# A change to a kernel

A Trainium2 kernel in raw Bass for eight cores. Each change is traced through the code before it is run; then its result is given, and at the end why.

## The inputs

The reference program's inputs, by name, type and shape, before any split over the cores:

~~~text
L0_attn_x: float32 [8, 2048, 1024]
L0_attn_Wq: float32 [1024, 1024]
L0_attn_Wk: float32 [1024, 1024]
L0_attn_Wv: float32 [1024, 1024]
L0_attn_Wo: float32 [1024, 1024]
L0_attn_Wd: float32 [1, 1024]
L0_attn_bd: float32 [1]
L0_attn_out_scale: float32 [1]
L0_ffn_kernel: float32 [1024, 1024]
L0_ffn_bias: float32 [1024]
L0_ffn_a: float32 [1024, 16]
L0_ffn_b: float32 [16, 1024]
L1_attn_W_write: float32 [1024, 1024]
L1_attn_W_read: float32 [1024, 1024]
L1_attn_decay: float32 []
L1_attn_log_alpha: float32 []
L1_ffn_W1: float32 [4096, 1024]
L1_ffn_b1: float32 [4096]
L1_ffn_W2: float32 [1024, 4096]
L1_ffn_b2: float32 [1024]
~~~

## The kernel

This version passes the check below. Parts that the changes do not touch are left out, as marked.

~~~python
import numpy as np
import ml_dtypes
import concourse.bass as bass
import concourse.mybir as mybir
from concourse.bass_utils import run_bass_kernel_spmd
F32 = mybir.dt.float32
BF16 = mybir.dt.bfloat16
FP8 = mybir.dt.float8e4
AF = mybir.ActivationFunctionType
ALU = mybir.AluOpType
AX = mybir.AxisListType
D = 1024
T = 2048
NC8 = 8
NT = 4
TS = 512
NCH = 16
DFF = 4096
NF = 32
CH = 2064
PAD = 16
NEG = -1.0e30
MAGIC = 12582912.0
QUN = 2.0 ** -9
EPS_LN = 1.0e-5
EPS_BN = 1.0e-5
EPS_LD = 1.0e-8
S_RX, S_CT, S_B1, S_IN = 0, 16, 80, 112
S_N = 128
class Waits:
    def __init__(self, eng):
        self.eng, self.had = eng, {}
    def wait_ge(self, sem, value):
        if value > self.had.get(sem.name, 0):
            self.had[sem.name] = value
            self.eng.wait_ge(sem, value)
SCORE0 = [(j, i) for j in range(NT) for i in range(4 * j, NCH)]
SCORE1 = [(j, i) for j in range(NT) for i in range(4 * j + 4)]
KA = 5
V0_STEPS = [(0, 0), (1, 0), (0, 1), (1, 1)] + [(c, hf) for c in range(2, NCH) for hf in range(2)]
V0_AT = {g: n + 1 for n, g in enumerate(V0_STEPS)}
S0_AT = {g: n + 1 for n, g in enumerate(SCORE0)}
S1_AT = {g: n + 1 for n, g in enumerate(SCORE1)}
MASK_TRI = {n: 1 + sum(i - 4 * j < 4 for j, i in SCORE0[:n]) for n, (j, i) in enumerate(SCORE0) if i - 4 * j < 4}
PASSES = [(0, 0, 0), (0, 1, 4), (1, 1, 0), (1, 0, 0)]
def ffn1_steps(lo):
    out = []
    for n in range(lo, 7):
        out += [("p1", n)] + ([("r12", n - 1), ("p7", n - 1)] if n > lo else []) + [("side", 2 * n), ("p5", n), ("p2", n)]
        out += ([("p4", n - 1)] if n > lo else []) + [("side", 2 * n + 1), ("p6", n), ("p3", n)]
    out += [("p1", 7), ("r12", 6), ("p7", 6), ("side", 14), ("p5", 7), ("p6", 7), ("p4", 6), ("side", 15)]
    return out + [("p2", 7), ("p7", 7), ("side", 16), ("p3", 7), ("r12", 7), ("side", 17), ("p4", 7)]
F1_STEPS = ffn1_steps(0)
F1_EIGHT = [f for n in range(4) for f in (n, n + 8)]
W7_STEPS = [g for g in F1_STEPS if g[0] in ("p1", "p2", "p3", "p4", "p5", "p6", "p7")]
W7_AT = {g: k + 1 for k, g in enumerate(W7_STEPS)}
W7_ACT = {g: k + 1 for k, g in enumerate(g for g in W7_STEPS if g[0] in ("p1", "p5", "p6", "p4"))}
W7_DVE = {g: k + 1 for k, g in enumerate(g for g in W7_STEPS if g[0] in ("p7", "p2", "p3"))}
GP_ORDER = (4, 5, 6, 7, 0, 1, 2, 3)
GP_AT = {ec: n + 1 for n, ec in enumerate(GP_ORDER)}
KERN_AT = {("p7", 5): (0, 1), ("p2", 6): (2,), ("p3", 6): (3,), ("p7", 6): (4, 5), ("p3", 7): (6, 7)}
W7_SUMS = ("T1", "S1", "S2", "T2", "S4", "T3", "S3", "T4")
W7_WHAT = {"p1": ("A11", "B11"), "p2": ("A12", "B21"), "p3": ("S4", "B22"), "p4": ("A22", "T4"),
# ... lines 64 to 68 left out
def count_ffn1():
    m = k = p = r = 0
    for e, (_, _, lo) in enumerate(PASSES):
        for f in F1_EIGHT if lo else ():
            for th in range(2):
                m, r = m + 1, r + 1
# ... lines 75 to 99 left out
HS_ORDER = [(0, s) for s in ("S1", "S2", "S3", "S4")] + [(u + 1, F2_NEXT[k]) for u, k in F2_STEPS if k in F2_NEXT and u < 3]
HS_AT = {g: n + 1 for n, g in enumerate(HS_ORDER)}
HS_READ = {"S1": "Y5", "S2": "X6", "S3": "X7", "S4": "Y3"}
UNIT_SLOT = [0, 1, 2, 3] * 4 + [0, 1, 2, 3, 6, 7] * 2 + [0, 1, 2, 3] + [4, 5, 3, 8] * 8
UNIT_FILL = [UNIT_SLOT[:u + 1].count(UNIT_SLOT[u]) for u in range(64)]
UNIT_PRIOR = [max((v for v in range(u) if UNIT_SLOT[v] == UNIT_SLOT[u]), default=None) for u in range(64)]
W1_RULE = {"S1": ("A21", "+", "A22"), "S2": ("S1", "-", "A11"), "S4": ("A12", "-", "S2"), "S3": ("A11", "-", "A21")}
W2_RULE = {"T1": ("B12", "-", "B11"), "T2": ("B22", "-", "T1"), "T4": ("B21", "-", "T2"), "T3": ("B22", "-", "B12")}
SUMS = {("w1", 0): [(s, k) for k in range(4) for s in ("S1", "S2", "S4", "S3")],
# ... lines 109 to 111 left out
SUM_UNIT = {("w1", 0): 0, ("w2", 0): 16, ("w1", 1): 32, ("w2", 1): 48}
def build_nc():
    nc = bass.Bass("TRN2", target_bir_lowering=False)
    ctx = []
    def din(name, shape, dt=F32):
        return nc.dram_tensor(name, shape, dt, kind="ExternalInput").ap()
# ... lines 118 to 120 left out
    Wv = din("Wv", [D, D])
    WoT = din("WoT", [D, D])
# ... lines 123 to 136 left out
    out = nc.dram_tensor("out", [T, D], F32, kind="ExternalOutput").ap()
    res_d = nc.dram_tensor("res_d", [T, D], F32, kind="Internal").ap()
    w1_d = nc.dram_tensor("w1_d", [128, 28672], FP8, kind="Internal").ap()
    w2_d = nc.dram_tensor("w2_d", [128, 28672], FP8, kind="Internal").ap()
    bnc = nc.dram_tensor("bnc", [1, 16], F32, kind="Internal").ap()
    def held_until_end(cm):
        h = cm.__enter__()
        ctx.append(cm)
        return h
    def sb(name, shape, dt):
        return held_until_end(nc.sbuf_tensor(name, shape, dt))
    def sem(name):
        return held_until_end(nc.semaphore(name))
    def sems(name, n):
        return [sem(f"{name}{k}") for k in range(n)]
    XN = sb("XN", [128, NC8 * CH], BF16)
    V = sb("V", [128, NCH * 1024], BF16)
    R = [sb(f"R{k}", [128, 8192], BF16) for k in range(6)]
    P = sb("P", [128, NCH * 512], BF16)
    XR = sb("XR", [128, 4096], F32)
    ident = sb("identS", [128, 128], BF16)
    MC = sb("MC", [128, 1024], F32)
    MS, CV = MC[:, 0:512], MC[:, 512:1024]
# ... lines 160 to 164 left out
    pb = [held_until_end(nc.psum_tensor(f"pb{k}", [128, 512], F32)) for k in range(8)]
# ... lines 166 to 168 left out
    PF = P.ap().bitcast(F32)
    ncol = [0]
    def cols(n=1):
        a = ncol[0]
        ncol[0] += n
        assert ncol[0] <= 208
        return col[:, a:a + n]
# ... lines 176 to 197 left out
    def xn(dc, t0, n):
        a = dc * CH + PAD + t0
        return XN[:, a:a + n]
    def xkey(dc, i):
        a = dc * CH + PAD - 1 + 128 * i
        return XN[:, a:a + 128]
    def xn_cols(c):
        return XN3[:, :, PAD + 128 * c:PAD + 128 * c + 128]
    def rows(w, k, n=1):
        if n == 1:
            return bass.AP(w.tensor, k * 128 * D, [[D, 128], [1, D]])
        return bass.AP(w.tensor, k * 128 * D, [[D, 128], [128 * D, n], [1, D]])
    def half_rows(w, k, a, n):
        if n == 1:
            return bass.AP(w.tensor, k * 128 * D + a, [[D, 128], [1, 512]])
        return bass.AP(w.tensor, k * 128 * D + a, [[D, 128], [128 * D, n], [1, 512]])
    def spread(w):
        return bass.AP(w.tensor, 0, [[0, 128], [1, D]])
    def wsq(r, k, a, n):
        return r[:, k * 1024 + a:k * 1024 + a + n]
    xr = [XR[:, 1024 * k:1024 * k + 1024] for k in range(4)]
# ... lines 219 to 232 left out
    DT = Rf[0][:, 2048:2560]
    b0r = Rf[0][:, 2560:3584]
    NG = R[0][:, 7168:7680]
# ... lines 236 to 240 left out
    def halves(r):
        return r.rearrange("p (h k c) -> p h k c", h=2, k=4)
    def quad(r):
        return r.rearrange("p (k c) -> p k c", k=4)
# ... lines 245 to 248 left out
    def w7_blk(g, name):
        at = {"A11": (0, 0), "A21": (0, 512), "A12": (1, 0), "A22": (1, 512), "S3": (0, 512), "T3": (0, 512)}
        if name[0] in "AB" or name in at:
            src = R[3 * (1 - g)] if name[0] in "AS" else R[3 * (1 - g) + 1]
            h, c = at.get(name) or {"B11": (0, 0), "B12": (0, 512), "B21": (1, 0), "B22": (1, 512)}[name]
            return halves(src.ap())[:, h, :, c:c + 512]
        return quad(w7_sum[g, name])
# ... lines 256 to 258 left out
    def w7_kept(step, n):
        i = {"p1": 0, "p2": 0, "p6": 1, "p3": 1, "p5": 2, "p7": 2}[step]
        return w7_tmp[0 if n % 2 == 0 else 1 if n < 4 else 2][i]
    def w7_out(step, n):
        m, hf = {"p2": (0, 0), "p3": (0, 512), "p4": (4, 0), "p7": (4, 512)}[step]
        return wsq(G if n >= 4 else Wp, n % 4 + m, hf, 512)
    def vc(c, hf):
        return V[:, c * 1024 + hf * 512:c * 1024 + hf * 512 + 512]
    def pt(i, a, n):
        return P[:, i * 512 + a:i * 512 + a + n]
# ... lines 269 to 271 left out
    def unit_place(u):
        n, blk = u % 16, u // 32
        k, i = divmod(n, 4)
        if u // 16 % 2 == 0:
            h, dc = i // 2, k + 4 * (i % 2)
            src = bass.AP(W1T.tensor, 128 * dc * DFF + 2048 * blk + 1024 * h, [[DFF, 128], [1, 1024]])
            return src, R8[5][:, 8192 * h + 1024 * dc:8192 * h + 1024 * dc + 1024]
        f = 2 * k + i % 2 + 8 * (i // 2)
        return rows(W2T, 16 * blk + f), R8[0][:, 1024 * f:1024 * f + 1024]
    def w1_piece(name, k):
        at = {"A11": 0, "A12": 1, "A21": 2, "S3": 2, "A22": 3}
        if name in at:
            return w1k[:, at[name], k, :]
        a = 4096 * {"S1": 0, "S2": 1, "S4": 2}[name] + 1024 * k
        return R8[2][:, a:a + 1024]
    def w2_piece(name, k):
        at = {"B11": (0, 0), "B12": (0, 512), "T3": (0, 512), "B21": (1, 0), "B22": (1, 512)}
        if name in at:
            h, c = at[name]
            return w2k[:, h, k, :].rearrange("p (f c) -> p f c", f=2)[:, :, c:c + 512]
        a = 4096 * {"T1": 0, "T2": 1, "T4": 2}[name] + 1024 * k
        return R8[1][:, a:a + 1024].rearrange("p (f c) -> p f c", f=2)
    Xs = XR.ap().bitcast(BF16).rearrange("p (n k c) -> p n k c", n=4, k=4)
    def x_blk(p, kh, th):
        a = PAD + TS * (2 * p + th)
        return XN3[:, 4 * kh:4 * kh + 4, a:a + TS]
# ... lines 298 to 302 left out
    def h_blk(u, th, kh):
        a = 256 * u + 128 * th
        return Hv[:, 8 * kh:8 * kh + 8, a:a + 128]
    stash = [(w1_d, 0, R8[5]), (w1_d, 16384, R8[2]), (w2_d, 0, R8[0]), (w2_d, 16384, R8[1])]
    def stash_ap(i, k):
        d, a, o = stash[i]
        n = 4096 if a == 0 else 3072
        return bass.AP(d.tensor, a + n * k, [[28672, 128], [1, n]]), o[:, n * k:n * k + n]
    d_small, d_ident, d_wd, d_b2, d_tab1, d_lora = (sem(f"d_{k}") for k in ("small", "ident", "wd", "b2", "tab1", "lora"))
    d_wvo = sems("d_wvo", 8)
    d_wol = sems("d_wol", 2)
    d_x = sems("d_x", 4)
    d_wp, d_qk = sems("d_wp", 2), sems("d_qk", 2)
    d_kn = sems("d_kn", 4)
    d_tab0, d_b0, d_thr = sem("d_tab0"), sem("d_b0"), sem("d_thr")
    d_st = sems("d_st", 4)
    d_turn = sems("d_turn", 2)
    d_res = sems("d_res", 6)
    d_ys = sems("d_ys", 6)
    d_unit = sems("d_unit", 9)
    d_yl = sems("d_yl", 8)
    d_out = sems("d_out", 8)
    d_put = sems("d_put", 4)
    d_get = sems("d_get", 4)
    m_wvo, m_turn, m_v0, m_w7, m_max, m_lora, m_gp = (sem(f"m_{k}") for k in ("wvo", "turn", "v0", "w7", "max", "lora", "gp"))
    m_s0, m_o0, m_v1, m_s1, m_pv, m_f1, m_f2 = (sem(f"m_{k}") for k in ("s0", "o0", "v1", "s1", "pv", "f1", "f2"))
    a_part, a_wvo, a_ln, a_land, a_v0, a_dec, a_w7, a_gp = (
        sem(f"a_{k}") for k in ("part", "wvo", "ln", "land", "v0", "dec", "w7", "gp"))
    a_mask, a_tab, a_tr, a_stat, a_v1, a_unit, a_keep, a_relu = (
        sem(f"a_{k}") for k in ("mask", "tab", "tr", "stat", "v1", "unit", "keep", "relu"))
    v_cst, v_part, v_wvo, v_pad, v_st, v_ag, v_nm, v_lgt, v_dec, v_ws, v_w7, v_idf, v_kq0, v_kq, v_mask, v_tab, v_p0, v_wf = (
        sem(f"v_{k}") for k in ("cst", "part", "wvo", "pad", "st", "ag", "nm", "lgt", "dec", "ws", "w7", "idf", "kq0", "kq", "mask", "tab",
                                "p0", "wf"))
    v_o0, v_ad, v_p1, v_pv, v_thr, v_unit, v_xs, v_b1, v_plus, v_hs, v_y = (
        sem(f"v_{k}") for k in ("o0", "ad", "p1", "pv", "thr", "unit", "xs", "b1", "plus", "hs", "y"))
    v_sum = {("w1", 0): sem("v_w1s0"), ("w2", 0): sem("p_w2s0"), ("w1", 1): sem("v_w1s1"), ("w2", 1): sem("v_w2s1")}
    p_b0, p_b2, p_thr = (sem(f"p_{k}") for k in ("b0", "b2", "thr"))
    def sum_done(w, blk, *which):
        name, k = which[:2]
        if which in SUMS[w, blk]:
            return v_sum[w, blk], SUMS[w, blk].index(which) + 1
        return v_unit, SUM_UNIT[w, blk] + 4 * k + 4
    def part_done(dc):
        return (v_part if dc % 2 else a_part), dc // 2 + 1
    def w7_ready(g, name):
        if name[0] in "ST":
            return v_ws, 8 * g + W7_SUMS.index(name) + 1
        return (d_qk if g else d_wp)[int(name in ("A12", "A22", "B21", "B22"))], 32
    def w7_done(g, dc, hf):
        n = 4 * g + dc % 4
        step = {(0, 0): "p2", (0, 1): "p3", (1, 0): "p4", (1, 1): "p7"}[dc // 4, hf]
        return (a_w7, W7_ACT["p4", n]) if step == "p4" else (v_w7, W7_DVE[step, n])
    def w1_ready(e, name, k, n):
        if e == 3:
            return d_get[1 if name in ("S1", "S2", "S4") else 0], 64
        if e == 0:
            return sum_done("w1", 0, name, k)
        return sum_done("w1", 1, name, k, n // 4)
    def w2_ready(e, name, k):
        if e == 3:
            return d_get[3 if name in ("T1", "T2", "T4") else 2], 64
        return sum_done("w2", PASSES[e][1], name, k)
    def turned(c):
        return d_turn[c % 2], 16 * (c // 2 + 1)
    def h_ready(e, f, th):
        return a_relu, RELU_AT[e, f, th]
    bank = {}
    def tensor(t):
        w = Waits(t)
        ring = [0]
        held = [None] * 8
        def take(name, sem, value):
            b = ring[0] % 8
            ring[0] += 1
            if held[b]:
                w.wait_ge(*held[b])
            held[b] = (sem, value)
            bank[name] = b
            return b
        def turn(c):
            b = take(("turn", c), a_land, c + 1)
            o = xna0[c % 4]
            w.wait_ge(v_nm, c + 1)
            w.wait_ge(d_ident, 16)
            for dc in range(NC8):
                i = t.transpose(pbB[b][:, dc * 128:(dc + 1) * 128], o[:, dc * 128:(dc + 1) * 128], ident[:, :])
            i.then_inc(m_turn, 1)
        def wvo_product(b, dc, hf, k, first, last):
            i = t.matmul(pb[b][:, :], wsq(R[0], k, dc * 128, 128), wsq(R[1], k, hf * 512, 512),
                         start=(k == first), stop=(k == last))
            if k == last:
                i.then_inc(m_wvo, 1)
        bs = [take(("part", dc), *part_done(dc)) for dc in range(8)]
        for k in range(KA):
            w.wait_ge(d_wvo[k], 32)
            for dc in range(8):
                wvo_product(bs[dc], dc, 1, k, 0, KA - 1)
        bs = []
        for dc in range(8):
            bs.append(take(("wvo", dc, 0), a_wvo, dc + 1))
            wvo_product(bs[dc], dc, 0, KA - 1, KA - 1, 7)
        for n in range(2):
            w.wait_ge(d_wol[n], 16)
            for dc in range(8):
                for k in (2 * n, 2 * n + 1):
                    wvo_product(bs[dc], dc, 0, k, KA - 1, 7)
        for k in range(KA, 8):
            w.wait_ge(d_wvo[k], 32)
            for dc in range(8):
                wvo_product(bs[dc], dc, 0, k, KA - 1, 7)
        for dc in range(8):
            b = take(("wvo", dc, 1), v_wvo, dc + 1)
            for k in range(KA, 8):
                wvo_product(b, dc, 1, k, KA, 7)
            if dc in (4, 6):
                turn((dc - 4) // 2)
        def v0(c, hf):
            b = take(("v0", c, hf), a_v0, V0_AT[c, hf])
            w.wait_ge(a_land, c + 1)
            for dc in range(8):
                w.wait_ge(v_wvo if hf else a_wvo, dc + 1)
                i = t.matmul(pb[b][:, :], xn(dc, 128 * c, 128), wsq(Wvo, dc, hf * 512, 512),
                             start=(dc == 0), stop=(dc == 7))
            i.then_inc(m_v0, 1)
# ... lines 427 to 430 left out
        X, Y, Z = {}, {}, {}
        for step, n in W7_STEPS:
            if step == "p1":
                X[n] = take(("w7x", n), a_w7, W7_ACT["p4", n])
                Y[n] = take(("w7y", n), v_w7, W7_DVE["p3", n])
                Z[n] = take(("w7z", n), v_w7, W7_DVE["p2", n])
            b = Z[n] if step == "p2" else Y[n] if step in ("p5", "p3") else X[n]
            if step == "p6":
# ... lines 439 to 529 left out
        def f1_product(e, b, name, n, rhs, first, last):
            for k in range(4):
                w.wait_ge(*w1_ready(e, name, k, n))
                i = t.matmul(pb[b][:, :], w1_piece(name, k)[:, 128 * n:128 * n + 128], rhs[:, k, :],
                             start=(first and k == 0), stop=(k == 3), skip_group_check=not (first and last))
            i.then_inc(m_f1, 1)
        def f1_seven(e, p, lo):
            X, Y, Z = {}, {}, {}
            for step, n in ffn1_steps(lo):
                if step == "p1":
                    X[n] = take(("f1x", e, n), a_relu, RELU_AT[e, n + 8, 0])
                    Y[n] = take(("f1y", e, n), v_plus, PLUS_AT[e, 1, n])
                    Z[n] = take(("f1z", e, n), v_plus, PLUS_AT[e, 0, n])
                    f1_product(e, X[n], "A11", n, x_blk(p, 0, 0), True, False)
                if step == "p7":
                    w.wait_ge(a_keep, KEEP_AT[e, 1, n])
                    w.wait_ge(v_xs, 4 * p + 3)
                    f1_product(e, X[n], "S3", n, Xs[:, 2], False, False)
                if step == "p5":
                    w.wait_ge(v_xs, 4 * p + 1)
                    f1_product(e, Y[n], "S1", n, Xs[:, 0], True, False)
                if step == "p2":
                    f1_product(e, Z[n], "A12", n, x_blk(p, 1, 0), True, True)
                if step == "p4":
                    w.wait_ge(v_plus, PLUS_AT[e, 2, n])
                    w.wait_ge(v_xs, 4 * p + 4)
                    f1_product(e, X[n], "A22", n, Xs[:, 3], False, True)
                if step == "p6":
                    w.wait_ge(a_keep, KEEP_AT[e, 0, n])
                    w.wait_ge(v_xs, 4 * p + 2)
                    f1_product(e, X[n], "S2", n, Xs[:, 1], False, False)
                if step == "p3":
                    w.wait_ge(a_keep, KEEP_AT[e, 2, n])
                    f1_product(e, Y[n], "S4", n, x_blk(p, 1, 1), False, True)
        def f1_eight(e, p):
            for f in F1_EIGHT:
                for th in range(2):
                    b = take(("f1", e, f, th), a_relu, RELU_AT[e, f, th])
                    for dc in range(8):
                        w.wait_ge(*w1_ready(e, "A11", dc % 4, 0))
                        a = 8192 * (f // 8) + 1024 * dc + 128 * (f % 8)
                        i = t.matmul(pb[b][:, :], R8[5][:, a:a + 128], xn(dc, TS * (2 * p + th), TS),
                                     start=(dc == 0), stop=(dc == 7))
                    i.then_inc(m_f1, 1)
        def f2(e):
            at = 28 * e
            where = {}
            for u, k in F2_STEPS:
                first, last = k in F2_OPENS, k in F2_ENDS
                x = k[0]
                if first:
                    end = "Z2" if x == "Z" else "Y3" if x == "Y" else "X4"
                    where[u, x] = take(("f2", e, u, x), v_y, at + F2_AT[u, end])
                else:
                    before = {"Y3": "Y5", "X6": "X1", "X7": "X6", "X4": "X7"}[k]
                    w.wait_ge(v_y, at + F2_AT[u, before])
                b = where[u, x]
                hn, wn = F2_WHAT[k]
                for f in range(8):
                    if hn:
                        w.wait_ge(v_hs, 16 * e + HS_AT[u, hn])
                        lhs = hs[hn][:, 128 * f:128 * f + 128]
                    else:
                        th, kh = {"X1": (0, 0), "Z2": (0, 1), "X4": (1, 1)}[k]
                        w.wait_ge(*h_ready(e, 8 * kh + f, u // 2))
                        lhs = Hv[:, 8 * kh + f, 256 * u + 128 * th:256 * u + 128 * th + 128]
                    w.wait_ge(*w2_ready(e, wn, f // 2))
                    i = t.matmul(pb[b][:, :], lhs, w2_piece(wn, f // 2)[:, f % 2, :],
                                 start=(first and f == 0), stop=(f == 7), skip_group_check=not (first and last))
                i.then_inc(m_f2, 1)
# ... lines 600 to 604 left out
    def vector(v):
        w = Waits(v)
        def ln_stats(n, buf):
            a, b = n % 2, n % 3
            w.wait_ge(v_ag, n - 1)
            v.bn_stats(st[a][:, 0:6], buf[:, 0:512]).then_inc(v_st, 1)
        def ln_stats2(n, buf):
            a, b = n % 2, n % 3
            v.bn_stats(st[a][:, 6:12], buf[:, 512:1024]).then_inc(v_st, 1)
            w.wait_ge(v_st, 2 * n + 2)
            v.bn_aggr(mv[b], st[a]).then_inc(v_ag, 1)
        def ln_norm(n, buf):
            b = n % 3
            w.wait_ge(a_ln, 2 * n + 2)
            v.tensor_scalar(xna[n % 2] if n >= NCH else xna0[n % 4], buf, mv[b][:, 0:1], rs[b], ALU.subtract, ALU.mult).then_inc(v_nm, 1)
        def ln0_a(c):
            w.wait_ge(d_x[c % 4], 16 * (c // 4 + 1))
            ln_stats(c, xr[c % 4])
            ln_stats2(c, xr[c % 4])
        def ln0_b(c):
            if c > 3:
                w.wait_ge(m_turn, c - 3)
                w.wait_ge(v_lgt, c - 3)
            ln_norm(c, xr[c % 4])
        def ln0_logit(c):
            w.wait_ge(d_wd, 16)
            w.wait_ge(v_nm, c + 1)
            w.wait_ge(v_lgt, c)
            v.scalar_tensor_tensor(wdj, xna0[c % 4], 1.0, wdr, ALU.mult, ALU.mult,
                                   accum_out=logit[:, c:c + 1]).then_inc(v_lgt, 1)
        v.memset(c_eps, EPS_LN)
        v.memset(c_eld, EPS_LD)
        v.memset(c_q, QUN)
        v.memset(c_mh, -0.5).then_inc(v_cst, 1)
        w.wait_ge(a_dec, 1)
        v.tensor_scalar_add(gam, eg, 1.0).then_inc(v_dec, 1)
        w.wait_ge(v_dec, 1)
        v.reciprocal(gam, gam).then_inc(v_dec, 1)
        for dc in range(NC8):
            v.memset(XN[:, dc * CH:dc * CH + PAD], 0.0).then_inc(v_pad, 1)
        w.wait_ge(d_small, 16)
        def wvo_sum(dc):
            w.wait_ge(m_wvo, 17 + dc)
            w.wait_ge(*part_done(dc))
            v.scalar_tensor_tensor(wsq(Wvo, dc, 512, 512), pb[bank["wvo", dc, 1]][:, :], osc, wvo_part[dc],
                                   ALU.mult, ALU.add).then_inc(v_wvo, 1)
        for dc in range(1, 8, 2):
            w.wait_ge(m_wvo, dc + 1)
            v.tensor_scalar(wvo_part[dc], pb[bank["part", dc]][:, :], osc, None, ALU.mult).then_inc(v_part, 1)
        ln0_a(0)
        ln0_a(1)
# ... lines 656 to 662 left out
        for dc in range(4, 8):
# ... lines 664 to 671 left out
        def w7_sum_made(g, name):
            x, op, y = W7_RULE[name]
            if g == 1:
                w.wait_ge(m_v0, 32)
            if g == 1 or name == "T4":
                w.wait_ge(m_turn, NCH)
            w.wait_ge(*w7_ready(g, x))
            w.wait_ge(*w7_ready(g, y))
            w.wait_ge(v_wvo, 8)
            v.tensor_tensor(w7_blk(g, name), w7_blk(g, x), w7_blk(g, y),
                            ALU.add if op == "+" else ALU.subtract).then_inc(v_ws, 1)
        def w7_plus(step, n):
            w.wait_ge(m_w7, W7_AT[step, n])
            w.wait_ge(a_w7, W7_ACT[{"p2": "p1", "p3": "p6", "p7": "p5"}[step], n])
            w.wait_ge(a_dec, 2)
            x = {"p2": "z", "p3": "y", "p7": "x"}[step]
            v.scalar_tensor_tensor(w7_out(step, n), pb[bank["w7" + x, n]][:, :], 1.0 / 32.0 if n >= 4 else alp,
                                   w7_kept(step, n), ALU.mult, ALU.add).then_inc(v_w7, 1)
        def kern_max(k):
            w.wait_ge(d_kn[k // 2], 16)
            v.reduce_max(wmx[:, k:k + 1], kqf[k // 2][:, 1024 * (k % 2):1024 * (k % 2) + 1024], axis=AX.X,
                         apply_absolute_value=True).then_inc(v_kq0, 1)
        def kern_step(k):
            w.wait_ge(v_kq0, 13)
            v.tensor_scalar(kqf[k], kqf[k], r0, MAGIC, ALU.mult, ALU.add).then_inc(v_kq, 1)
            w.wait_ge(v_kq, 2 * k + 1)
            v.tensor_scalar(kqf[k], kqf[k], -MAGIC, s0, ALU.add, ALU.mult).then_inc(v_kq, 1)
# ... lines 699 to 701 left out
        for step, n in W7_STEPS:
            if step in ("p7", "p2", "p3"):
                w7_plus(step, n)
            if (step, n) == ("p3", 0):
                w.wait_ge(v_lgt, NCH)
                v.tensor_scalar(ldt, logit, small[:, S_IN:S_IN + 1], None, ALU.add).then_inc(v_dec, 1)
                w7_sum_made(1, "T1")
            if (step, n) == ("p3", 1):
# ... lines 710 to 740 left out
        def mask_tri(n):
            if n not in MASK_TRI:
                return
            j, i = SCORE0[n]
            k = i - 4 * j
            m, wd, u0 = n % 3, 128 * (k + 1), 384 - 128 * k
            w.wait_ge(d_tab0, 32)
            w.wait_ge(v_p0, n - 2)
            v.scalar_tensor_tensor(mask[m][:, 0:wd], DT[:, u0:u0 + wd], ld[:, i:i + 1], NG[:, u0:u0 + wd],
                                   ALU.mult, ALU.add).then_inc(v_mask, 1)
# ... lines 751 to 762 left out
        todo = {g: list(s) for g, s in SUMS.items()}
        def unit_end(lag, *after):
            while begun[0] - ended[0] > lag:
                u = ended[0]
                ended[0] += 1
                w.wait_ge(a_unit, u + 1)
                for a in after:
                    w.wait_ge(*a)
                v.tensor_scalar(unit_place(u)[1], stage[UNIT_SLOT[u]], 2.0 * QUN, QUN, ALU.min, ALU.subtract,
                                saturate=False).then_inc(v_unit, 1)
        def unit_step(n, hi, *after):
            for _ in range(n):
                if begun[0] < hi:
                    begun[0] += 1
                unit_end(1, *after)
        def weight_sums(g, n, *after):
            rule, piece = (W1_RULE, w1_piece) if g[0] == "w1" else (W2_RULE, w2_piece)
            while n and todo[g] and SUM_UNIT[g] + 4 * todo[g][0][1] + 3 < ended[0]:
                name, *where = todo[g].pop(0)
                k = where[0]
                x, op, y = rule[name]
                w.wait_ge(v_unit, SUM_UNIT[g] + 4 * k + 4)
                w.wait_ge(*sum_done(*g, x, *where))
                w.wait_ge(*sum_done(*g, y, *where))
                for a in after:
                    w.wait_ge(*a)
                o, x, y = piece(name, k), piece(x, k), piece(y, k)
                if len(where) == 2:
                    o, x, y = (z[:, 512 * where[1]:512 * where[1] + 512] for z in (o, x, y))
                v.tensor_tensor(o, x, y, ALU.add if op == "+" else ALU.subtract,
                                saturate=False).then_inc(v_sum[g], 1)
                n -= 1
        def x_sum(p, n, *after):
            x, y = {1: (x_blk(p, 0, 1), x_blk(p, 0, 0)), 2: (x_blk(p, 1, 1), Xs[:, 0]),
                    3: (x_blk(p, 1, 1), x_blk(p, 0, 1)), 4: (x_blk(p, 1, 0), Xs[:, 1])}[n]
            if n % 2 == 0:
                w.wait_ge(v_xs, 4 * p + n // 2)
            for a in after:
                w.wait_ge(*a)
            v.tensor_tensor(Xs[:, n - 1], x, y, ALU.subtract).then_inc(v_xs, 1)
        for j in range(NT):
# ... lines 804 to 848 left out
            if j == 2:
                w.wait_ge(p_thr, 2)
                v.reciprocal(rq, gsr).then_inc(v_thr, 1)
                w.wait_ge(v_thr, 2)
                v.tensor_scalar(rq, rq, QUN, None, ALU.mult).then_inc(v_thr, 1)
            for m in range(4):
                if j == 2:
# ... lines 856 to 898 left out
        w.wait_ge(d_small, 16)
        v.tensor_scalar(b1h, b1h, 1.0 / QUN, None, ALU.mult).then_inc(v_b1, 1)
        def f1_plus(e, step, n):
            x, i = {"p7": ("x", 2), "p2": ("z", 0), "p3": ("y", 1)}[step]
            w.wait_ge(m_f1, F1_AT[e, step, n])
            w.wait_ge(a_keep, KEEP_AT[e, i, n])
            o = tmp[n % 2][i]
            v.tensor_tensor(o, pb[bank["f1" + x, e, n]][:, :], o, ALU.add).then_inc(v_plus, 1)
        def h_sum(e, u, name):
# ... lines 908 to 920 left out
            v.tensor_tensor(hv[name], x, y, op).then_inc(v_hs, 1)
        def f2(e, side):
            p, at = PASSES[e][0], 28 * e
            for name in ("S1", "S2", "S3", "S4"):
                h_sum(e, 0, name)
            y_at = {}
            for s, (u, k) in enumerate(F2_STEPS):
                row, hf = F2_GOES[k]
                c = 8 * p + 2 * u + row
                w.wait_ge(m_f2, at + s + 1)
                if (c, hf) in y_at:
                    w.wait_ge(v_y, y_at[c, hf])
                elif e in (0, 2):
                    w.wait_ge(d_yl[c % 8], 16 * (c // 8 + 1))
                else:
                    w.wait_ge(v_y, at)
                y = yrow[c][:, 512 * hf:512 * hf + 512]
                v.tensor_tensor(y, pb[bank["f2", e, u, k[0]]][:, :], y, ALU.add).then_inc(v_y, 1)
                y_at[c, hf] = at + s + 1
                if k in F2_NEXT and u < 3:
                    h_sum(e, u + 1, F2_NEXT[k])
                side(s)
        def f1_seven(e, lo, side):
            for step, n in ffn1_steps(lo):
                if step in ("p7", "p2", "p3"):
                    f1_plus(e, step, n)
                if step == "side":
                    side(n)
        weight_sums(("w1", 0), 16)
        f1_seven(0, 0, lambda n: None)
        read1, read2 = (m_f1, F1_END[0]), (m_f2, 28)
        def side(s):
            if s < 24 and s % 3 < 2:
                unit_step(1, 48, read1, (d_put[0], 64))
            if s == 24:
                unit_end(0, read1, (d_put[0], 64))
        f2(0, side)
        later, todo["w1", 1] = todo["w1", 1][16:], todo["w1", 1][:16]
        for q in range(8):
            weight_sums(("w1", 1), 2, read1, (d_put[0], 64), (d_put[1], 64))
            unit_step(2 - q % 2, 64, read2, (d_put[2], 64))
            weight_sums(("w2", 1), 1, read2, (d_put[2], 64), (d_put[3], 64))
        def side(n):
            if n < 12:
                unit_step(1, 64, read2, (d_put[2], 64))
            if n == 12:
                unit_end(0, read2, (d_put[2], 64))
            weight_sums(("w2", 1), 1 if n < 12 else 2, read2, (d_put[2], 64), (d_put[3], 64))
        f1_seven(1, 4, side)
        weight_sums(("w2", 1), 16, read2, (d_put[2], 64), (d_put[3], 64))
        todo["w1", 1] += later
        def side(s):
            if 1 <= s < 5:
                x_sum(1, s, (m_f1, F1_END[1]))
            elif s >= 5:
                weight_sums(("w1", 1), 1, (m_f1, F1_END[1]))
        f2(1, side)
        for e in (2, 3):
            f1_seven(e, 0, lambda n: None)
            f2(e, lambda s: None)
    def scalar(s):
        w = Waits(s)
        s.dma_start(small[:, :], small_in).then_inc(d_small, 16)
        s.dma_start(ident[:, :], ident_in).then_inc(d_ident, 16)
        def read_bank(o, name, done, scale=None):
            b = pb[bank[name]][:, :]
            i = s.copy(o, b) if scale is None else s.activation(o, b, AF.Copy, scale=scale)
            i.then_inc(done, 1)
        def ln_scale(n):
            b = n % 3
            w.wait_ge(v_ag, n + 1)
            w.wait_ge(v_cst, 1)
            s.activation(lnv[b], mv[b][:, 1:2], AF.Ln, bias=c_eps).then_inc(a_ln, 1)
            w.wait_ge(a_ln, 2 * n + 1)
            s.activation(rs[b], lnv[b], AF.Exp, scale=-0.5).then_inc(a_ln, 1)
        def land(c):
            w.wait_ge(m_turn, c + 1)
            w.wait_ge(v_pad, 8)
            s.copy(xn_cols(c), pbB[bank["turn", c]].rearrange("p (a c) -> p a c", a=NC8)).then_inc(a_land, 1)
# ... lines 1000 to 1006 left out
        for dc in range(0, 8, 2):
            w.wait_ge(m_wvo, dc + 1)
            read_bank(wvo_part[dc], ("part", dc), a_part, osc)
        for dc in range(8):
            w.wait_ge(m_wvo, 9 + dc)
            read_bank(wsq(Wvo, dc, 0, 512), ("wvo", dc, 0), a_wvo, osc)
            if dc in (2, 4):
                ln_scale((dc - 2) // 2)
# ... lines 1015 to 1043 left out
        def mask_exp(n):
# ... lines 1045 to 1052 left out
            else:
# ... lines 1054 to 1056 left out
                s.activation(mask[m], Bc, AF.Exp, bias=ldb_c[j][:, i:i + 1], scale=ld[:, i:i + 1]).then_inc(a_mask, 1)
        def gproj(j, side):
            for n, ec in enumerate(GP_ORDER):
                w.wait_ge(m_gp, 8 * j + n + 1)
                read_bank(g_sb[:, ec * 512:(ec + 1) * 512], ("gp", j, ec), a_gp)
                side(n)
# ... lines 1063 to 1066 left out
        def stat(n=1):
            for _ in range(n):
                u = stat_n[0]
                if u == 64:
                    return
                stat_n[0] += 1
                k = u % 4
                w.wait_ge(d_st[k], 16 * (u // 4 + 1))
                w.wait_ge(v_dec, 8)
                s.activation(st_slot[k], st_slot[k], AF.Abs, accum_out=wsum[:, u:u + 1]).then_inc(a_stat, 1)
        def unit_begin(n, hi):
            for _ in range(n):
                u = begun[0]
                if u == hi:
                    return
                begun[0] += 1
                buf = stage[UNIT_SLOT[u]]
                w.wait_ge(d_unit[UNIT_SLOT[u]], 16 * UNIT_FILL[u])
                w.wait_ge(v_thr, 3)
                s.activation(buf, buf, AF.Relu, bias=c_q,
                             scale=rq[:, u // 16 % 2:u // 16 % 2 + 1]).then_inc(a_unit, 1)
# ... lines 1088 to 1126 left out
        def keep(e, step, n):
            x, i = {"p1": ("x", 0), "p5": ("y", 2), "p6": ("x", 1)}[step]
            w.wait_ge(m_f1, F1_AT[e, step, n])
            before = {0: (n - 2, 0), 1: (n - 2, 1), 2: (n + 6, 1)}[i]
            if n >= PASSES[e][2] + 2:
                w.wait_ge(a_relu, RELU_AT[(e,) + before])
            elif e:
                m = 6 + n % 2
                before = {0: (m, 0), 1: (m, 1), 2: (m + 8, 1)}[i]
                w.wait_ge(a_relu, RELU_AT[(e - 1,) + before])
            s.copy(tmp[n % 2][i], pb[bank["f1" + x, e, n]][:, :]).then_inc(a_keep, 1)
        def relu(e, f, th, src):
            b = PASSES[e][1]
            w.wait_ge(v_b1, 1)
            s.activation(Hv[:, f, 512 * th:512 * th + 512], src, AF.Relu, scale=QUN ** -2,
                         bias=b1h[:, 16 * b + f:16 * b + f + 1]).then_inc(a_relu, 1)
        def f1_seven(e, side=lambda n: None):
            for step, n in ffn1_steps(PASSES[e][2]):
                if step == "side":
                    side(n)
                if step in ("p1", "p5", "p6"):
                    keep(e, step, n)
                if step == "r12":
                    w.wait_ge(v_plus, PLUS_AT[e, 1, n])
                    relu(e, n, 1, tmp[n % 2][1])
                if step == "p7":
                    w.wait_ge(v_plus, PLUS_AT[e, 2, n])
                    relu(e, n + 8, 1, tmp[n % 2][2])
                if step == "p2":
                    w.wait_ge(v_plus, PLUS_AT[e, 0, n])
                    relu(e, n, 0, tmp[n % 2][0])
                if step == "p4":
                    w.wait_ge(m_f1, F1_AT[e, "p4", n])
                    relu(e, n + 8, 0, pb[bank["f1x", e, n]][:, :])
        f1_seven(0)
        for n in range(24):
            if n % 3 < 2:
                unit_begin(1, 48)
        for q, f in enumerate(F1_EIGHT):
            for th in range(2):
                w.wait_ge(m_f1, F1_AT[1, f, th])
                relu(1, f, th, pb[bank["f1", 1, f, th]][:, :])
            unit_begin(2 - q % 2, 64)
        f1_seven(1, lambda n: unit_begin(1, 64) if n < 12 else None)
        f1_seven(2)
        f1_seven(3)
    def gpsimd(g):
        w = Waits(g)
        for k in range(8):
            g.dma_start(wsq(R[0], k, 0, 1024), rows(Wv, k)).then_inc(d_wvo[k], 16)
            if k < KA - 1:
                g.dma_start(wsq(R[1], k, 512, 512), half_rows(WoT, k, 512, 1)).then_inc(d_wvo[k], 16)
            else:
                g.dma_start(wsq(R[1], k, 0, 1024), rows(WoT, k)).then_inc(d_wvo[k], 16)
            if k == KA - 1:
                wo = R[1].rearrange("p (k c) -> p k c", k=8)
                g.dma_start(wo[:, 0:2, 0:512], half_rows(WoT, 0, 0, 2)).then_inc(d_wol[0], 16)
                g.dma_start(wo[:, 2:4, 0:512], half_rows(WoT, 2, 0, 2)).then_inc(d_wol[1], 16)
        w.wait_ge(d_x[3], 16)
        for k in range(2):
            g.dma_start(R[3][:, k * 4096:(k + 1) * 4096], rows(Ww, 4 * k, 4)).then_inc(d_wp[k], 16)
            g.dma_start(R[4][:, k * 4096:(k + 1) * 4096], rows(WrT, 4 * k, 4)).then_inc(d_wp[k], 16)
        w.wait_ge(m_wvo, 24)
        for k in range(2):
            g.dma_start(R[0][:, k * 4096:(k + 1) * 4096], rows(Wq, 4 * k, 4)).then_inc(d_qk[k], 16)
            g.dma_start(R[1][:, k * 4096:(k + 1) * 4096], rows(Wk, 4 * k, 4)).then_inc(d_qk[k], 16)
        w.wait_ge(m_w7, len(W7_STEPS))
        for q in range(4):
# ... lines 1195 to 1197 left out
        def resid_load(c):
            if c < 6:
                w.wait_ge(v_wf, 16)
            else:
                w.wait_ge(d_ys[c % 6], 16 * (c // 6))
            g.dma_start(rbuf[c], rows(x_in, c)).then_inc(d_res[c % 6], 16)
        def resid_bias(c):
            w.wait_ge(d_res[c % 6], 16 * (c // 6 + 1))
            w.wait_ge(d_b0, 16)
            g.tensor_add(rbuf[c], rbuf[c], b0r).then_inc(p_b0, 1)
# ... lines 1208 to 1211 left out
        for j in range(NT):
# ... lines 1213 to 1232 left out
            for m in range(4):
                c = 4 * j + m
                w.wait_ge(v_pv, 2 * c + 2)
                g.dma_start(rows(res_d, c), rbuf[c]).then_inc(d_ys[c % 6], 16)
                if m in (1, 2) and j < 3:
                    resid_load(c + 5)
        for n, (name, k) in enumerate(SUMS["w2", 0]):
            x, op, y = W2_RULE[name]
            w.wait_ge(v_unit, SUM_UNIT["w2", 0] + 4 * k + 4)
            w.wait_ge(*sum_done("w2", 0, x, k))
            w.wait_ge(*sum_done("w2", 0, y, k))
            g.tensor_tensor(w2_piece(name, k), w2_piece(x, k), w2_piece(y, k),
                            ALU.add if op == "+" else ALU.subtract, saturate=False).then_inc(v_sum["w2", 0], 1)
    def sync(s):
        w = Waits(s)
        def x_load(c):
            s.dma_start(xr[c % 4], rows(x_in, c)).then_inc(d_x[c % 4], 16)
        w.wait_ge(d_wvo[5], 32)
        x_load(0)
        x_load(1)
        w.wait_ge(d_wvo[7], 32)
        x_load(2)
        x_load(3)
        s.dma_start(wdr, spread(Wd)).then_inc(d_wd, 16)
        for c in range(4, NCH):
            w.wait_ge(v_nm, c - 3)
            x_load(c)
        s.dma_start(ngm, negT[:, 512:1024]).then_inc(d_tab1, 16)
        for k in range(4):
            w.wait_ge(m_w7, W7_AT["p4", 3])
            s.dma_start(kqf[k], rows(kern, 2 * k, 2)).then_inc(d_kn[k], 16)
        w.wait_ge(m_w7, len(W7_STEPS))
        s.dma_start(Rf[0][:, 1536:2560], tabF[:, 0:1024]).then_inc(d_tab0, 16)
# ... lines 1266 to 1271 left out
        def stat_load(n=1):
            for _ in range(n):
# ... lines 1274 to 1281 left out
                dc, q = divmod(u, 4)
                src = rows(W2T, u - 32)
                if u < 32:
                    src = bass.AP(W1T.tensor, 128 * dc * DFF + q * 1024, [[DFF, 128], [1, 1024]])
# ... lines 1286 to 1325 left out
        def res_load(c):
            w.wait_ge(d_ys[c % 6], 16 * (c // 6 + 1))
            if c < 8:
                for k in range(10, NCH):
                    w.wait_ge(d_ys[k % 6], 16 * (k // 6 + 1))
                w.wait_ge(v_unit, 32)
            else:
                w.wait_ge(d_out[c % 8], 32)
            s.dma_start(yrow[c], rows(res_d, c)).then_inc(d_yl[c % 8], 16)
        def stash_store(i, k):
            o, src = stash_ap(i, k)
            g = (("w1", 0), ("w2", 0))[i // 2]
            w.wait_ge(v_sum[g], 16)
            s.dma_start(o, src).then_inc(d_put[i], 16)
        def stash_load(i):
            w.wait_ge(d_put[i], 64)
            for k in range(4):
                src, o = stash_ap(i, k)
                s.dma_start(o, src).then_inc(d_get[i], 16)
# ... lines 1345 to 1354 left out
        def store(e, s_n, u, k):
            row, hf = F2_GOES[k]
            c = 8 * PASSES[e][0] + 2 * u + row
            w.wait_ge(v_y, 28 * e + s_n + 1)
            s.dma_start(bass.AP(out.tensor, c * 128 * D + 512 * hf, [[D, 128], [1, 512]]),
                        yrow[c][:, 512 * hf:512 * hf + 512]).then_inc(d_out[c % 8], 16)
        def f2_stores(e, side):
            n = {}
            for s_n, (u, k) in enumerate(F2_STEPS):
                at = (u,) + F2_GOES[k]
                n[at] = n.get(at, 0) + 1
                if n[at] == (1 if F2_GOES[k] == (1, 0) else 2):
                    store(e, s_n, u, k)
                side(s_n)
        def side(s_n):
            if s_n in (7, 13, 20):
                c = 8 + 2 * (7, 13, 20).index(s_n)
                res_load(c)
                res_load(c + 1)
# ... lines 1374 to 1419 left out
    def c(x):
        return np.ascontiguousarray(np.asarray(x, dtype=f))
# ... lines 1422 to 1457 left out
~~~

## The check

Each version is built for the chip and then run in the instruction-level simulator with its race detector on. The run must end, and the outputs must be finite and agree with the reference within bounds. A version can fail by a data race, a semaphore race, a deadlock, NaN or inf, wrong values, a read of memory that it has not written, or a refusal by the build. The simulator fills memory that was never written with NaN and refuses most reads of bytes that still belong to an earlier tile.

## Change 1, to the kernel above

~~~diff
--- before.py
+++ after.py
@@ -42,7 +42,7 @@
 S0_AT = {g: n + 1 for n, g in enumerate(SCORE0)}
 S1_AT = {g: n + 1 for n, g in enumerate(SCORE1)}
 MASK_TRI = {n: 1 + sum(i - 4 * j < 4 for j, i in SCORE0[:n]) for n, (j, i) in enumerate(SCORE0) if i - 4 * j < 4}
-PASSES = [(0, 0, 0), (0, 1, 4), (1, 1, 0), (1, 0, 0)]
+PASSES = [(0, 0, 0), (0, 1, 6), (1, 1, 0), (1, 0, 0)]
 def ffn1_steps(lo):
     out = []
     for n in range(lo, 7):
@@ -51,7 +51,7 @@
     out += [("p1", 7), ("r12", 6), ("p7", 6), ("side", 14), ("p5", 7), ("p6", 7), ("p4", 6), ("side", 15)]
     return out + [("p2", 7), ("p7", 7), ("side", 16), ("p3", 7), ("r12", 7), ("side", 17), ("p4", 7)]
 F1_STEPS = ffn1_steps(0)
-F1_EIGHT = [f for n in range(4) for f in (n, n + 8)]
+F1_EIGHT = [f for n in range(6) for f in (n, n + 8)]
 W7_STEPS = [g for g in F1_STEPS if g[0] in ("p1", "p2", "p3", "p4", "p5", "p6", "p7")]
 W7_AT = {g: k + 1 for k, g in enumerate(W7_STEPS)}
 W7_ACT = {g: k + 1 for k, g in enumerate(g for g in W7_STEPS if g[0] in ("p1", "p5", "p6", "p4"))}
@@ -310,7 +310,10 @@
         return bass.AP(d.tensor, a + n * k, [[28672, 128], [1, n]]), o[:, n * k:n * k + n]
     d_small, d_ident, d_wd, d_b2, d_tab1, d_lora = (sem(f"d_{k}") for k in ("small", "ident", "wd", "b2", "tab1", "lora"))
     d_wvo = sems("d_wvo", 8)
+    d_raw = sems("d_raw", 2)
+    v_raw = sem("v_raw")
     d_wol = sems("d_wol", 2)
+    d_wor = sem("d_wor")
     d_x = sems("d_x", 4)
     d_wp, d_qk = sems("d_wp", 2), sems("d_qk", 2)
     d_kn = sems("d_kn", 4)
@@ -342,6 +345,7 @@
         if which in SUMS[w, blk]:
             return v_sum[w, blk], SUMS[w, blk].index(which) + 1
         return v_unit, SUM_UNIT[w, blk] + 4 * k + 4
+    raw_v, raw_o = xr[2], xr[3][:, 0:512]
     def part_done(dc):
         return (v_part if dc % 2 else a_part), dc // 2 + 1
     def w7_ready(g, name):
@@ -393,23 +397,26 @@
             if k == last:
                 i.then_inc(m_wvo, 1)
         bs = [take(("part", dc), *part_done(dc)) for dc in range(8)]
-        for k in range(KA):
+        for dc in range(8):
+            w.wait_ge(v_raw, 2 if dc < 4 else 3)
+            wvo_product(bs[dc], dc, 1, 0, 0, KA - 1)
+        for k in range(1, KA):
             w.wait_ge(d_wvo[k], 32)
             for dc in range(8):
                 wvo_product(bs[dc], dc, 1, k, 0, KA - 1)
         bs = []
-        for dc in range(8):
-            bs.append(take(("wvo", dc, 0), a_wvo, dc + 1))
-            wvo_product(bs[dc], dc, 0, KA - 1, KA - 1, 7)
-        for n in range(2):
+        for n, ks in enumerate((range(0, 2), range(2, KA))):
             w.wait_ge(d_wol[n], 16)
             for dc in range(8):
-                for k in (2 * n, 2 * n + 1):
-                    wvo_product(bs[dc], dc, 0, k, KA - 1, 7)
+                if n == 0:
+                    bs.append(take(("wvo", dc, 0), a_wvo, dc + 1))
+                for k in ks:
+                    wvo_product(bs[dc], dc, 0, k, 0, 7)
         for k in range(KA, 8):
             w.wait_ge(d_wvo[k], 32)
             for dc in range(8):
-                wvo_product(bs[dc], dc, 0, k, KA - 1, 7)
+                wvo_product(bs[dc], dc, 0, k, 0, 7)
+        w.wait_ge(d_wor, 16)
         for dc in range(8):
             b = take(("wvo", dc, 1), v_wvo, dc + 1)
             for k in range(KA, 8):
@@ -636,6 +643,11 @@
         v.memset(c_eld, EPS_LD)
         v.memset(c_q, QUN)
         v.memset(c_mh, -0.5).then_inc(v_cst, 1)
+        w.wait_ge(d_raw[1], 16)
+        v.tensor_copy(wsq(R[1], 0, 512, 512), raw_o).then_inc(v_raw, 1)
+        w.wait_ge(d_raw[0], 16)
+        for q in range(2):
+            v.tensor_copy(wsq(R[0], 0, 512 * q, 512), raw_v[:, 512 * q:512 * q + 512]).then_inc(v_raw, 1)
         w.wait_ge(a_dec, 1)
         v.tensor_scalar_add(gam, eg, 1.0).then_inc(v_dec, 1)
         w.wait_ge(v_dec, 1)
@@ -956,17 +968,16 @@
                 unit_end(0, read1, (d_put[0], 64))
         f2(0, side)
         later, todo["w1", 1] = todo["w1", 1][16:], todo["w1", 1][:16]
-        for q in range(8):
-            weight_sums(("w1", 1), 2, read1, (d_put[0], 64), (d_put[1], 64))
-            unit_step(2 - q % 2, 64, read2, (d_put[2], 64))
+        for q in range(12):
+            weight_sums(("w1", 1), 2 if q < 8 else 0, read1, (d_put[0], 64), (d_put[1], 64))
+            if q < 11:
+                unit_step(2 - q % 2, 64, read2, (d_put[2], 64))
+            if q == 11:
+                unit_end(0, read2, (d_put[2], 64))
             weight_sums(("w2", 1), 1, read2, (d_put[2], 64), (d_put[3], 64))
         def side(n):
-            if n < 12:
-                unit_step(1, 64, read2, (d_put[2], 64))
-            if n == 12:
-                unit_end(0, read2, (d_put[2], 64))
-            weight_sums(("w2", 1), 1 if n < 12 else 2, read2, (d_put[2], 64), (d_put[3], 64))
-        f1_seven(1, 4, side)
+            weight_sums(("w2", 1), 1, read2, (d_put[2], 64), (d_put[3], 64))
+        f1_seven(1, 6, side)
         weight_sums(("w2", 1), 16, read2, (d_put[2], 64), (d_put[3], 64))
         todo["w1", 1] += later
         def side(s):
@@ -980,6 +991,7 @@
             f2(e, lambda s: None)
     def scalar(s):
         w = Waits(s)
+        s.dma_start(raw_o, half_rows(WoT, 0, 512, 1)).then_inc(d_raw[1], 16)
         s.dma_start(small[:, :], small_in).then_inc(d_small, 16)
         s.dma_start(ident[:, :], ident_in).then_inc(d_ident, 16)
         def read_bank(o, name, done, scale=None):
@@ -1166,22 +1178,22 @@
             for th in range(2):
                 w.wait_ge(m_f1, F1_AT[1, f, th])
                 relu(1, f, th, pb[bank["f1", 1, f, th]][:, :])
-            unit_begin(2 - q % 2, 64)
-        f1_seven(1, lambda n: unit_begin(1, 64) if n < 12 else None)
+            if q < 11:
+                unit_begin(2 - q % 2, 64)
+        f1_seven(1)
         f1_seven(2)
         f1_seven(3)
     def gpsimd(g):
         w = Waits(g)
-        for k in range(8):
+        wo = R[1].rearrange("p (k c) -> p k c", k=8)
+        for k in range(1, 8):
             g.dma_start(wsq(R[0], k, 0, 1024), rows(Wv, k)).then_inc(d_wvo[k], 16)
-            if k < KA - 1:
-                g.dma_start(wsq(R[1], k, 512, 512), half_rows(WoT, k, 512, 1)).then_inc(d_wvo[k], 16)
-            else:
-                g.dma_start(wsq(R[1], k, 0, 1024), rows(WoT, k)).then_inc(d_wvo[k], 16)
+            a = 512 if k < KA else 0
+            g.dma_start(wsq(R[1], k, a, 512), half_rows(WoT, k, a, 1)).then_inc(d_wvo[k], 16)
             if k == KA - 1:
-                wo = R[1].rearrange("p (k c) -> p k c", k=8)
                 g.dma_start(wo[:, 0:2, 0:512], half_rows(WoT, 0, 0, 2)).then_inc(d_wol[0], 16)
-                g.dma_start(wo[:, 2:4, 0:512], half_rows(WoT, 2, 0, 2)).then_inc(d_wol[1], 16)
+                g.dma_start(wo[:, 2:KA, 0:512], half_rows(WoT, 2, 0, KA - 2)).then_inc(d_wol[1], 16)
+        g.dma_start(wo[:, KA:8, 512:1024], half_rows(WoT, KA, 512, 8 - KA)).then_inc(d_wor, 16)
         w.wait_ge(d_x[3], 16)
         for k in range(2):
             g.dma_start(R[3][:, k * 4096:(k + 1) * 4096], rows(Ww, 4 * k, 4)).then_inc(d_wp[k], 16)
@@ -1247,10 +1259,12 @@
         w = Waits(s)
         def x_load(c):
             s.dma_start(xr[c % 4], rows(x_in, c)).then_inc(d_x[c % 4], 16)
+        s.dma_start(raw_v, rows(Wv, 0)).then_inc(d_raw[0], 16)
         w.wait_ge(d_wvo[5], 32)
         x_load(0)
         x_load(1)
-        w.wait_ge(d_wvo[7], 32)
+        w.wait_ge(d_wor, 16)
+        w.wait_ge(v_raw, 3)
         x_load(2)
         x_load(3)
         s.dma_start(wdr, spread(Wd)).then_inc(d_wd, 16)
~~~

### Trace

1. The diff, in order.
   - `PASSES[1]` gets `lo` 6 instead of 4, and `F1_EIGHT` grows from 8 to 12 blocks f.
   - Semaphores `d_raw[2]`, `v_raw` and `d_wor` are added.
   - `raw_v, raw_o` are fp32 places in `XR` (slots 2 and 3).
   - Tensor: the partial products for k=0 wait on `v_raw`. The left half of Wvo now starts at k=0. A wait on `d_wor` precedes the last products.
   - Vector: three `tensor_copy` casts into `R[1]` and `R[0]`. The loop over q runs 12 trips, and the `side` of pass 1 loses its unit work.
   - Scalar: one DMA into `raw_o`, and `unit_begin` stops after q=10.
   - Gpsimd: Wv and WoT loads start at k=1, with regrouped left and right halves.
   - Sync: a DMA into `raw_v`, and new waits ahead of `x_load(2)`.

2. Start-up, who writes k=0. `raw_v` (128×1024 fp32) comes from `rows(Wv, 0)` and `raw_o` (128×512) from `half_rows(WoT, 0, 512, 1)`. Both are fp32 to fp32 on SP and ACT, so no cast is asked of HWDGE, and the Trainium skill's DMA page ties casting to GpSimd. VectorE casts SBUF fp32 to bf16, which is legal. `v_raw`=1 means WoT row block 0, right half; 2 adds Wv columns 0..511; 3 adds 512..1023. Product dc reads Wv columns 128·dc, so dc 0..3 need 2 and dc 4..7 need 3. The code waits `2 if dc < 4 else 3`. This matches.

3. Can `x_load(2)` or `x_load(3)` overwrite raw data still being read? Sync waits `w.wait_ge(v_raw, 3)` first, and all three copies are then complete. `x_load(0)` and `x_load(1)` use slots 0 and 1 only. Closed.

4. Left and right halves of WoT.
   - Right half for k=1..4 comes in the k loop; left half for k=5..7 also does (`a = 512 if k < KA else 0`).
   - `d_wol[0]` covers left k=0,1. `d_wol[1]` covers left k=2..4, three blocks.
   - `d_wor` covers right k=5..7.
   - Tensor waits `d_wol[n]` for `range(0,2)` and `range(2,5)`, `d_wvo[k]` at 32 for 5..7, then `d_wor` at 16. Wv k=1..4 was waited in the partial loop, and k=0 through `v_raw`=3.
   - Each left bank starts at k==0, its first matmul, and stops at k=7. The right bank starts at KA.

   `m_wvo` still counts 8+8+8=24, as gpsimd waits. No cycle appears: the raw DMAs have no predecessor and the vector copies wait only on them.

5. Unit counts in pass 1. Vector starts with begun=ended=48. Steps per q are 2,1,2,1,…: begun is 50, 51, 53, 54, 56, 57, 59, 60, 62, 63, 64 after q=0..10, and `unit_end(0)` at q=11 ends unit 63. Scalar begins the same 16 units over q=0..10. Counts agree.

6. Seven-product part with lo=6: steps for n=6 and n=7 only. `keep` for e=1 has n < 8, so it takes the `elif` with m=6 or 7 of pass 0. Pass 2 then asks `RELU_AT` of (1, 6..7) and 14..15, which the seven-step part still provides. `count_ffn1` is partly left out, but its printed loop uses `F1_EIGHT if lo`.

7. Which weight bytes do the extra eight-product blocks read? `f1_eight` reads `R8[5]` at `8192 * (f // 8) + 1024 * dc + 128 * (f % 8)`. Before, f%8 was at most 3, columns 0..511 of each 1024-wide piece. Now f=4,12,5,13 read columns 512..767. By `unit_place`, h=1 with dc 0..3 sits at 8192+1024·dc. The name map puts A21 and S3 at the same index 2 of `w1k` (its definition is left out, yet the four 4096-wide blocks of `R8[5]` place index 2 at 8192). So f=12 and 13 with dc 0..3 read A21, columns 512..767.

8. Who writes there meanwhile? `weight_sums(("w1", 1), ...)` makes S3 = A11 − A21 in place over A21, in column halves `512 * where[1]`. The `SUMS` list for ("w1",1) is left out. Its first 16 entries must nonetheless hold half 1: `w1_ready` for n=6,7 asks for half n//4=1, and `later` is added only after `f1_seven(1, 6, side)`, whose `f1_plus` needs those products. Sixteen entries are exactly 4 names × 4 k. Hence half-1 S3 is written during q=0..7, two sums per trip, over columns 512..1023, with `after` waits of `read1` (end of pass 0) and the two `d_put` only.

9. Does anything order that write against f=12? The tensor wait is `w1_ready(e, "A11", dc % 4, 0)`, which falls to `v_unit` at most 48, already met; it says nothing of S3. Indirect order is worth running.
   - f=12 is index 9 of `F1_EIGHT`, products 18 and 19. Product 18 takes the bank of product 10, so it waits for the relu of index 5.
   - Before that relu, ACT began units 54 and 55 at q=4. If the loads wait for the slot (slots repeat every 4; `unit_load` is left out), unit 55 needs unit 51 ended, which vector does at q=2, after sums 1..6.
   - So at best sums 1..6 precede the read of f=12, and even those would hand it S3 in place of A21.
   - S1 reads A21 and must precede S3 for each k, so the fourth S3 is sum 8 or later. It is not ordered before the read.

10. Is the reverse order given, read before write? Sums 15 and 16, at q=7, follow `unit_end` of unit 57, which ACT begins at q=6 after the relu of index 6. Nothing in vector's path waits for index 9, f=12. The last S3 write and the matmul read of the same A21 columns are unordered both ways. The half-0 sums wait on `F1_END[1]` through `later`; the half-1 sums have no such wait, although their columns are now read by the eight products.

11. Weighing. Start-up and counts hold. The fault is VectorE's in-place S3 for half 1 against TensorE's A21 reads for f=12 and 13. Where the write lands first, hidden blocks 12 and 13 also get finite wrong values, but those surface only at the output comparison. The unordered pair is there on every schedule and is met earlier. The forecast is a data race in pass 1.

Verdict before the run: it fails with a data race (chance of passing: 4 in 100).

### Result

The version failed with a data race.

~~~text
RaceCondition: Single-core race (core 0)
READ(R5) without proper synchronization with prior op WRITE(R5) which is DVE instruction #604, but this READ is only synchronized with DVE instructions through #601.
Prior Instruction I-6629 : DVE TensorTensor out=[dt.float8e4@R5_set+9728:[[16384, 128], [1, 512]]] in=[dt.float8e4@R5_set+1536:[[16384, 128], [1, 512]], dt.float8e4@R5_set+9728:[[16384, 128], [1, 512]]] op=AluOpType.subtract  update:S[v_w1s1]++1
Current Instruction I-3853 :  PE Matmult out=[dt.float32@pb7_set:[[512, 128], [1, 512]]] in=[dt.bfloat16@XN_set+2080:[[16512, 128], [1, 512]], dt.float8e4@R5_set+9728:[[16384, 128], [1, 128]]] start_tensor_calc=False stop_tensor_calc=False tile_size=(128, 128) tile_position=(0, 0) 
~~~

## Trying a fix

Steps 8 to 10 found this. R5+9728 is 8192+1024+512: the write, DVE #604, is S3 of k=1, half 1; the read is f=12, dc=1. Synchronization reaches only #601. S3 must follow f=13's last product, yet stalling within the q loop blocks unit_end, hence S3 moves last.

~~~diff
--- before.py
+++ after.py
@@ -111,4 +111,5 @@
         ("w2", 1): [(s, k) for k in range(4) for s in ("T1", "T2", "T4", "T3")]}
 SUM_UNIT = {("w1", 0): 0, ("w2", 0): 16, ("w1", 1): 32, ("w2", 1): 48}
+SUMS["w1", 1] = sorted(SUMS["w1", 1][:16], key=lambda g: g[0] == "S3") + SUMS["w1", 1][16:]
 def build_nc():
     nc = bass.Bass("TRN2", target_bir_lowering=False)
@@ -970,5 +971,5 @@
         later, todo["w1", 1] = todo["w1", 1][16:], todo["w1", 1][:16]
         for q in range(12):
-            weight_sums(("w1", 1), 2 if q < 8 else 0, read1, (d_put[0], 64), (d_put[1], 64))
+            weight_sums(("w1", 1), 2 if q < 6 else 0, read1, (d_put[0], 64), (d_put[1], 64))
             if q < 11:
                 unit_step(2 - q % 2, 64, read2, (d_put[2], 64))
@@ -978,4 +979,5 @@
         def side(n):
             weight_sums(("w2", 1), 1, read2, (d_put[2], 64), (d_put[3], 64))
+        weight_sums(("w1", 1), 4, (m_f1, F1_AT[1, 13, 1]), (d_put[0], 64), (d_put[1], 64))
         f1_seven(1, 6, side)
         weight_sums(("w2", 1), 16, read2, (d_put[2], 64), (d_put[3], 64))
~~~

The q loop makes the twelve S1, S2 and S4 sums; the four S3 sums then wait for F1_AT[1, 13, 1], after every eight-product read. Those products need only relus and units already served, so no cycle appears. sum_done indexes the same reordered list, and sixteen sums still precede later. The risk is a left-out user of the old order, or a later fault that this race hid; both seem small. Chance of passing: 87 in 100.

The patched version passed the check.

The run confirms that the four half-1 S3 sums, put last and held for `F1_AT[1, 13, 1]`, leave no reported race or deadlock; it was not run on a chip. This cures the fault. It gives up the overlap of those sums with the eight products. That a stall within the q loop "blocks unit_end" stops the products only if the left-out `unit_load` waits for the slot: a guess. Half 0 already waits on `F1_END[1]`.

## Why change 1 failed

A sum made in place over A21 may be written only after the last product that reads those columns as A21. The reader's `w1_ready(e, "A11", dc % 4, 0)` counts units in `v_unit` and does not hold back VectorE.

In the kernel before the change, f % 8 stopped at 3, so the reads kept to columns 0..511 and half 1 to 512..1023.

A chip would be harmed: engines run unsynchronised apart from semaphores, as the Trainium skill's architecture page states, and the code needs A21 where S3 may stand.

The trace in hindsight. Steps 7 to 10 decided it, and they hold. The result settles the doubt about the left-out `SUMS` list, inferred in step 8: a half-1 S3 is made before pass 1 is done with A21. Step 9 also rested on the left-out `unit_load`, and step 7 on the left-out definition of `w1k`; the write's output at 9728 confirms the latter. The start-up and unit counts of steps 2 to 5 stand in the patched version too.

To carry over. When a block count moves between two schemes that share a weight buffer, recompute the columns each scheme reads against the column split of any in-place sum, and check that the sum waits for the last of those reads.
